# A change to a kernel

A Trainium2 kernel in raw Bass. Each change is traced through the code before it is run; then its result is given, and at the end why.

## The inputs

From the reference program:

~~~python
kernel_name = 'mk_dlrm_tower_d1_rec_r8_4a1598'
~~~

The reference program's inputs, by name, type and shape:

~~~text
r_dense_t: float32 [512, 256]
ids: int32 [512, 26]
tbl_0: float32 [1250, 64]
tbl_1: float32 [125000, 64]
tbl_2: float32 [125000, 64]
tbl_3: float32 [125000, 64]
tbl_4: float32 [1250, 64]
tbl_5: float32 [12500, 64]
tbl_6: float32 [1250, 64]
tbl_7: float32 [1000, 64]
tbl_8: float32 [12500, 64]
tbl_9: float32 [12500, 64]
tbl_10: float32 [1000, 64]
tbl_11: float32 [1000, 64]
tbl_12: float32 [1000, 64]
tbl_13: float32 [12500, 64]
tbl_14: float32 [1000, 64]
tbl_15: float32 [12500, 64]
tbl_16: float32 [12500, 64]
tbl_17: float32 [1250, 64]
tbl_18: float32 [1250, 64]
tbl_19: float32 [1250, 64]
tbl_20: float32 [1000, 64]
tbl_21: float32 [12500, 64]
tbl_22: float32 [1000, 64]
tbl_23: float32 [1250, 64]
tbl_24: float32 [1000, 64]
tbl_25: float32 [1000, 64]
W_top1: float32 [768, 512]
b_top1: float32 [512]
W_top2: float32 [512, 256]
b_top2: float32 [256]
W_top3: float32 [256, 1]
L0_rec_Wd: float32 [128, 256]
L0_rec_gd: float32 [128]
L0_rec_bd: float32 [128]
L0_rec_Ws: float32 [128, 64]
L0_rec_gs: float32 [128]
L0_rec_bs: float32 [128]
L0_rec_Wsi: float32 [32, 26]
L0_rec_gsi: float32 [32]
L0_rec_bsi: float32 [32]
L0_rec_Wl: float32 [512, 528]
L0_rec_gl: float32 [512]
L0_rec_bl: float32 [512]
~~~

## The kernel

This version passes the check below. Lines that stand in the diff are not repeated here, as marked.

~~~python
from contextlib import ExitStack
import concourse.bass as bass
from concourse import mybir
F32 = mybir.dt.float32
F32R = mybir.dt.float32r
BF16 = mybir.dt.bfloat16
I32 = mybir.dt.int32
ALU = mybir.AluOpType
ACT = mybir.ActivationFunctionType
AX_X = mybir.AxisListType.X
P = 128
B = 512
N = 26
D = 64
E = 128
PR = 32
DD = 256
MAXD, DIMS = 512, 384
H1, H2 = 512, 256
EPS = 1e-5
BB = P // PR
R = BB * N
GT = 4
GB = BB * GT
KS = 8
TB = GB * KS
TILES = B // TB
G_LAG, S_LAG, Y_LAG, YN_LAG, Z_LAG = 1, 2, 3, 4, 5
SPREAD, OUTPUTS, ZVAR, NORMALISE, LAYER1, LAYER2, LAYER3 = (9, 13), 15, 19, 20, 20, 22, 23
BACK = LAYER3 // KS
QC = 8
YW = PR + 2
NSPLIT = 9
# ... lines 34 to 40 stand in the diff
    return at
NPAR = _cols()
CC = {}
def _ccols():
    at = 0
    for name, width in [("ident", P), ("centre", P), ("ones", P), ("eps", 1), ("block", BB), ("mp", PR),
                        ("mq", QC * PR), ("split", 6)]:
        CC[name] = (at, at + width)
# ... lines 49 to 55 stand in the diff
        def sem(name):
# ... lines 57 to 64 stand in the diff
        wsc = sb("wsc", [P, P])
        wsg = sb("wsg", [P, P])
        wst = sb("wst", [P, P])
        wst_hi = sb("wst_hi", [P, P], F32R)
        wst_lo = sb("wst_lo", [P, P], F32R)
        gram = sb("gram", [P, P])
        wsic = sb("wsic", [P, PR])
# ... lines 72 to 92 stand in the diff
        evar = sb("evar", [R, 2, GT])
        estd = sb("estd", [R, 2, GT])
        erstd = sb("erstd", [R, 2, GT])
        embs = sb("embs", [R, 2, GT * D])
        smat = sb("smat", [P, 2, GB * PR], F32R)
        ysq = sb("ysq", [P, GB, PR])
        yvar = sb("yvar", [P, 2, GB])
        ystd = sb("ystd", [P, 2, GB])
        yrstd = sb("yrstd", [P, 2, GB])
        yn = sb("yn", [P, 2, GB, YW])
        zs = sb("zs", [P, B // GB, GT, YW])
        feat = sb("feat", [P, QC + 1, B])
        zsq = sb("zsq", [P, 4, TB])
        zstd = sb("zstd", [P, TB])
        zrstd = sb("zrstd", [P, TB])
        zn = sb("zn", [P, 3, TB])
        h1 = sb("h1", [P, 4, TB])
        h2 = sb("h2", [P, 2, TB])
        y_out = sb("y_out", [1, B])
        def pb(name):
            return ctx.enter_context(nc.psum_tensor(name, [P, 512], F32))
        ps_t, ps_g, ps_s, ps_z, ps_a, ps_b = (pb(f"ps_{n}") for n in "tgszab")
        ps_y = [pb(f"ps_y{n}") for n in range(2)]
        def pv(name, rows=P):
            a, b = COLS[name]
            return par[0:rows, a:b]
        def cv(name, rows=P):
            a, b = CC[name]
            return con[0:rows, a:b]
        ids_in, par_in, con_in, ws_in = sem("ids_in"), sem("par_in"), sem("con_in"), sem("ws_in")
        dense_in, wd_in, wl_in, w1_in, w2_in = sem("dense_in"), sem("wd_in"), sem("wl_in"), sem("w1_in"), sem("w2_in")
        emb_in = [sem(f"emb_in{k}") for k in range(KS)]
# ... lines 125 to 132 stand in the diff
        y_done, ysq_done, yvar_done, ystd_done = sem("y_done"), sem("ysq_done"), sem("yvar_done"), sem("ystd_done")
        prod_done, erstd_done, yrstd_done, zrstd_done = sem("prod_done"), sem("erstd_done"), sem("yrstd_done"), sem("zrstd_done")
        yn_done, z_done, zs_done = sem("yn_done"), sem("z_done"), sem("zs_done")
        feat_done, wl_done, zsq_done, zvar_done = sem("feat_done"), sem("wl_done"), sem("zsq_done"), sem("zvar_done")
        zstd_done, zn_done, l1_done, h1_done = sem("zstd_done"), sem("zn_done"), sem("l1_done"), sem("h1_done")
        l2_done, h2_done, l3_done, y_ready = sem("l2_done"), sem("h2_done"), sem("l3_done"), sem("y_ready")
        block = ctx.enter_context(nc.Block())
        def wait(eng, s, value):
            if not isinstance(value, int) or value > 0:
                eng.wait_ge(s, value)
        def has(s):
            return not isinstance(s, int) or 0 <= s < TILES * KS
        def at(s, n):
            return isinstance(s, int) and s == n
        def tile_work(i, k, works):
            for offset, work in works:
                t = i - offset // KS
                if offset % KS == k and (not isinstance(t, int) or 0 <= t < TILES):
                    work(t)
        def run_steps(eng, step):
            for i in range(BACK):
                for k in range(KS):
                    step(i, k)
            with eng.Fori(BACK, TILES) as i:
                for k in range(KS):
                    step(i, k)
            for i in range(TILES, TILES + BACK):
                for k in range(KS):
# ... lines 161 to 176 stand in the diff
            sp.dma_start(out, y_out[0:1, :]).then_inc(out_done, 16)
# ... lines 178 to 194 stand in the diff
                            bass.IndirectOffsetOnAxis(ap=idx[:, k, t:t + 1], axis=0)
                        ).then_inc(emb_in[k], 16)
            gather_tile(0)
            with pool.Fori(1, TILES) as i:
                gather_tile(i)
        @block.tensor
        def _(pe):
# ... lines 202 to 243 stand in the diff
                              feat[:, c, bass.ds(TB * t, TB)], start=c == 0, stop=c == QC)
                if o == 3:
                    last.then_inc(wl_done, 1)
            def zvar(t):
                pe.wait_ge(zsq_done, t + 1)
                wait(pe, y_ready, t)
                for o in range(4):
                    last = mm(ps_b[:, 0:TB], cv("ones"), zsq[:, o, :], start=o == 0, stop=o == 3)
# ... lines 252 to 258 stand in the diff
                        last = mm(ps_b[:, o * TB:(o + 1) * TB], w1[:, c, o * P:(o + 1) * P], rhs, start=c == 0, stop=c == 4)
                    if o == 3:
                        last.then_inc(l1_done, 1)
            def layer2(t):
                pe.wait_ge(h1_done, t + 1)
                pe.wait_ge(w2_in, 16)
                for o in range(2):
                    for c in range(4):
                        last = mm(ps_b[:, o * TB:(o + 1) * TB], w2[:, c, o * P:(o + 1) * P], h1[:, c, :],
                                  start=c == 0, stop=c == 3)
                last.then_inc(l2_done, 1)
            def layer3(t):
                pe.wait_ge(h2_done, t + 1)
                for c in range(2):
                    last = mm(ps_b[0:1, 2 * TB:3 * TB], par[:, COLS["w3"][0] + c:COLS["w3"][0] + c + 1], h2[:, c, :],
                              start=c == 0, stop=c == 1)
                last.then_inc(l3_done, 1)
            def step(i, k):
                s = KS * i + k
                if has(s):
                    pe.wait_ge(emb_in[k], 16 * GT * i + 16 * GT)
                    wait(pe, embt_done, s)
                    for h in range(2):
                        last = nc.tensor.transpose(ps_t[:, h * R:(h + 1) * R], emb[:, k, h * P:(h + 1) * P],
                                                   con[0:R, CC["ident"][0]:CC["ident"][0] + R])
# ... lines 284 to 289 stand in the diff
                        last = mm(ps_g[0:R, h * P:(h + 1) * P], embt[:, slot, h * R:(h + 1) * R], gram[:, :],
                                  start=True, stop=True)
# ... lines 292 to 297 stand in the diff
                        last = mm(ps_s[:, h * P:(h + 1) * P], embs[:, slot, h * P:(h + 1) * P],
                                  fold[:, :, :], start=True, stop=True)
# ... lines 300 to 305 stand in the diff
                    mm(ps_y[slot][:, :], wst_hi[:, :], smat[:, slot, :], start=False, stop=False)
                    mm(ps_y[slot][:, :], wst_lo[:, :], smat[:, slot, :], start=False, stop=True).then_inc(y_done, 1)
                g, slot = s - Z_LAG, (k - Z_LAG) % 2
                if has(g):
                    pe.wait_ge(yn_done, g + 1)
                    wait(pe, zs_done, g)
                    for b in range(GB):
                        j, r = b % BB, b // BB
                        last = mm(ps_z[j * PR:(j + 1) * PR, r * YW:(r + 1) * YW], yn[:, slot, b, 0:PR], yn[:, slot, b, :],
                                  start=True, stop=True)
                    last.then_inc(z_done, 1)
# ... lines 317 to 335 stand in the diff
            def deviation(t):
                act.wait_ge(zvar_done, t + 1)
                nc.scalar.activation(zstd[:, :], ps_b[:, 0:TB], ACT.Sqrt, bias=eps(P), scale=1.0 / MAXD).then_inc(zstd_done, 1)
            def relu1(t):
                act.wait_ge(l1_done, t + 1)
                for o in range(4):
                    last = nc.scalar.activation(h1[:, o, :], ps_b[:, o * TB:(o + 1) * TB], ACT.Relu, bias=b1f[:, o:o + 1])
                last.then_inc(h1_done, 1)
            def relu2(t):
                act.wait_ge(l2_done, t + 1)
                for o in range(2):
                    last = nc.scalar.activation(h2[:, o, :], ps_b[:, o * TB:(o + 1) * TB], ACT.Relu,
                                                bias=par[:, COLS["b2"][0] + o:COLS["b2"][0] + o + 1])
                last.then_inc(h2_done, 1)
            def result(t):
                act.wait_ge(l3_done, t + 1)
                nc.scalar.activation(y_out[0:1, bass.ds(TB * t, TB)], ps_b[0:1, 2 * TB:3 * TB], ACT.Copy).then_inc(y_ready, 1)
            def step(i, k):
                s = KS * i + k
                if has(s):
                    act.wait_ge(t_done, s + 1)
                    wait(act, quad_done, s - 1)
                    nc.scalar.activation(embt[:, k % 2, :], ps_t[:, 0:2 * R], ACT.Copy).then_inc(embt_done, 1)
                g, slot = s - YN_LAG, (k - YN_LAG) % 2
                if has(g):
                    act.wait_ge(yvar_done, g + 1)
                    nc.scalar.activation(ystd[:, slot, :], yvar[:, slot, :], ACT.Sqrt, bias=eps(P), scale=1.0 / PR).then_inc(ystd_done, 1)
                g, slot = s - S_LAG, (k - S_LAG) % 2
                if has(g):
                    act.wait_ge(s_done, g + 1)
                    wait(act, y_done, g - 1)
                    for h in range(2):
                        nc.scalar.activation(smat[0:D, slot, h * 2 * P:(h + 1) * 2 * P], ps_s[h * D:(h + 1) * D, 0:2 * P],
                                             ACT.Copy).then_inc(smat_hi, 1)
                g, slot = s - G_LAG, (k - G_LAG) % 2
                if has(g):
                    act.wait_ge(evar_done, g + 1)
                    nc.scalar.activation(estd[:, slot, :], evar[:, slot, :], ACT.Sqrt, bias=eps(R), scale=1.0 / E).then_inc(estd_done, 1)
                g, slot = s - Y_LAG, (k - Y_LAG) % 2
                if has(g):
                    act.wait_ge(y_done, g + 1)
                    wait(act, yvar_done, g)
                    nc.scalar.activation(ysq[:, :, :], ps_y[slot][:, :], ACT.Square).then_inc(ysq_done, 1)
                tile_work(i, k, ((ZVAR, square_z), (LAYER3, relu2)))
                g = s - Z_LAG
                if has(g):
# ... lines 382 to 387 stand in the diff
            v = nc.vector
            links = [0]
            def link(ins):
# ... lines 391 to 474 stand in the diff
                dst = feat[:, :, bass.ds(TB * t + TB // 2 * half, TB // 2)].rearrange("p c (m j) -> p c m j", j=BB)
                for u in range(4):
                    n = QC + 1 if u < 2 else QC
                    for j in range(BB):
                        last = v.tensor_copy(dst[u * PR:(u + 1) * PR, 0:n, :, j],
                                             src[j * PR:(j + 1) * PR, u:u + 4 * (n - 1) + 1:4, :])
                last.then_inc(feat_done, 1)
            def normalise(t):
                dve.wait_ge(zstd_done, t + 1)
                v.reciprocal(zrstd[:, :], zstd[:, :]).then_inc(zrstd_done, 1)
                dve.wait_ge(zrstd_done, t + 1)
                v.tensor_tensor(zn[:, :, :], ps_a[:, 0:3 * TB].rearrange("p (o b) -> p o b", b=TB),
                                zrstd[:, :].unsqueeze(1).to_broadcast([P, 3, TB]), ALU.mult).then_inc(zn_done, 1)
            def step(i, k):
                s = KS * i + k
                g, slot, ring = s - G_LAG, (k - G_LAG) % 2, (k - G_LAG) % KS
                rows = emb[:, ring, :].rearrange("p (t d) -> p t d", d=D)
                if has(g):
                    dve.wait_ge(quad_done, g + 1)
                    v.tensor_tensor(prod[:, :, :], ps_g[0:R, 0:GT * D].rearrange("p (t d) -> p t d", d=D), rows, ALU.mult).then_inc(prod_done, 1)
                    dve.wait_ge(prod_done, g + 1)
                    v.reduce_sum(evar[:, slot, :], prod[:, :, :], AX_X).then_inc(evar_done, 1)
                g, slot = s - YN_LAG, (k - YN_LAG) % 2
                if has(g):
# ... lines 499 to 504 stand in the diff
                                    yrstd[:, slot, :].unsqueeze(2).to_broadcast([P, GB, PR]), ALU.mult).then_inc(yn_done, 1)
                g, slot = s - S_LAG, (k - S_LAG) % 2
                if has(g):
                    for h in range(2):
                        dve.wait_ge(smat_hi, 2 * g + h + 1)
                        part = smat[:, slot, h * 2 * P:(h + 1) * 2 * P]
                        last = v.tensor_tensor(part[D:2 * D, :], ps_s[h * D:(h + 1) * D, 0:2 * P], part[0:D, :].bitcast(F32), ALU.subtract)
                    last.then_inc(smat_lo, 1)
                g, slot = s - G_LAG, (k - G_LAG) % 2
                if has(g):
                    dve.wait_ge(estd_done, g + 1)
                    v.reciprocal(erstd[:, slot, :], estd[:, slot, :]).then_inc(erstd_done, 1)
                    dve.wait_ge(erstd_done, g + 1)
                    wait(dve, s_done, g - 1)
                    v.tensor_tensor(embs[:, slot, :].rearrange("p (t d) -> p t d", d=D), rows,
                                    erstd[:, slot, :].unsqueeze(2).to_broadcast([R, GT, D]), ALU.mult).then_inc(embs_done, 1)
                tile_work(i, k, ((NORMALISE, normalise),))
                g, slot = s - Y_LAG, (k - Y_LAG) % 2
                if has(g):
# ... lines 524 to 535 stand in the diff
    import concourse.bacc as bacc
    from concourse.bass_utils import run_bass_kernel_spmd as run
    a = {n: np.asarray(x) for n, x in inputs.items()}
    tables = [a[f"tbl_{n}"] for n in range(N)]
    starts = np.concatenate([[0], np.cumsum([t.shape[0] for t in tables])[:-1]]).astype(np.int32)
    def cols(x, n):
        return x.reshape(n, P).T
    par = np.zeros((P, NPAR), np.float32)
    def put(name, x):
        c0, c1 = COLS[name]
        par[:x.shape[0], c0:c1] = x
    gsi, bsi = a["L0_rec_gsi"], a["L0_rec_bsi"]
    put("wsi", np.tile(a["L0_rec_Wsi"].T, (BB, 1)))
    put("gs", cols(a["L0_rec_gs"], 1))
    put("gd", cols(a["L0_rec_gd"], 1))
# ... lines 551 to 557 stand in the diff
    put("b1", cols(a["b_top1"], 4))
    put("b2", cols(a["b_top2"], 2))
    put("w3", cols(a["W_top3"][:, 0], 2))
    put("bs", np.tile(a["L0_rec_bs"], (NSPLIT, 1)))
    con = np.zeros((P, NCON), np.float32)
    rows = np.arange(P)
    def const(name, x):
        c0, c1 = CC[name]
        con[:x.shape[0], c0:c1] = x
    const("ident", np.eye(P))
    const("centre", np.eye(P) - 1.0 / E)
    const("ones", np.ones((P, P)))
    const("eps", np.full((P, 1), EPS))
    const("block", rows[:R, None] // N == np.arange(BB))
    const("mp", rows[:, None] % PR == np.arange(PR))
    const("mq", (rows[:, None, None] // PR + 4 * np.arange(QC)[:, None] == np.arange(PR)).reshape(P, -1))
    const("split", np.concatenate([rows[:NSPLIT, None] // 3 == np.arange(3), rows[:NSPLIT, None] % 3 == np.arange(3)], 1))
    wl = np.zeros((4, PR, QC, MAXD), np.float32)
    wlt = a["L0_rec_Wl"].T
    for p in range(PR):
        for q in range(p):
            wl[q % 4, p, q // 4] = wlt[(p + 1) * p // 2 + q + 1]
    wx = wlt[[(p + 1) * p // 2 for p in range(PR)]]
# ... lines 581 to 588 stand in the diff
        "wd": a["L0_rec_Wd"].T.reshape(2, P, E).transpose(1, 0, 2),
        "dense": a["r_dense_t"].T.reshape(2, P, B).transpose(1, 0, 2),
        "wl": wl.reshape(P, QC, MAXD),
        "wx": wx,
        "w1": np.concatenate([w1[:DIMS], w1[MAXD:]]).reshape(5, P, H1).transpose(1, 0, 2),
        "w2": a["W_top2"].reshape(4, P, H2).transpose(1, 0, 2),
    }
    arrays = {n: np.ascontiguousarray(x) for n, x in arrays.items()}
    nc = bacc.Bacc("TRN2", target_bir_lowering=False, num_devices=1)
    args = [nc.dram_tensor(f"in_{n}", x.shape, mybir.dt.from_np(x.dtype), kind="ExternalInput").ap() for n, x in arrays.items()]
    out = nc.dram_tensor("out", (1, B), F32, kind="ExternalOutput").ap()
    dlrm_program(nc, *args, out)
    r = run(nc, [{f"in_{n}": x for n, x in arrays.items()}], core_ids=[0])
    return r.results[0]["out"].reshape(B, 1)
~~~

## The check

Each version is built for the chip and then run in the instruction-level simulator with its race detector on. The run must end, and the outputs must be finite and agree with the reference within bounds. A version can fail by a data race, a semaphore race, a deadlock, NaN or inf, wrong values, a read of memory that it has not written, or a refusal by the build. The simulator fills memory that was never written with NaN and refuses most reads of bytes that still belong to an earlier tile.

## Change 1, to the kernel above

~~~diff
--- before.py
+++ after.py
@@ -34,7 +34,7 @@
 COLS = {}
 def _cols():
     at = 0
-    for name, width in [("wsi", PR), ("gs", 1), ("gd", 1), ("bd", 1), ("gp", 1), ("bp", 1), ("gq", QC),
+    for name, width in [("wsi", PR), ("gs", 1), ("gd", 1), ("bd", 1), ("gp", 1), ("bp", 1), ("gq", QC + 1),
                         ("bq", QC), ("gl", 3), ("bl", 3), ("b1", 4), ("b2", 2), ("w3", 2), ("bs", E)]:
         COLS[name] = (at, at + width)
         at += width
@@ -49,7 +49,7 @@
         at += width
     return at
 NCON = _ccols()
-def dlrm_program(nc, table, ids, base, par_d, con_d, ws_d, wd_d, dense_d, wl_d, wx_d, w1_d, w2_d, out):
+def dlrm_program(nc, table, ids, par_d, con_d, ws_d, wd_d, dense_d, wl_d, wx_d, w1_d, w2_d, out):
     with ExitStack() as ctx:
         def sb(name, shape, dt=F32):
             return ctx.enter_context(nc.sbuf_tensor(name, shape, dt))
@@ -57,8 +57,7 @@
             return ctx.enter_context(nc.semaphore(name))
         par = sb("par", [P, NPAR])
         con = sb("con", [P, NCON])
-        idx_all = sb("idx_all", [R, B // BB], I32)
-        idx_base = sb("idx_base", [R, 1], I32)
+        idx_all = sb("idx_all", [R, B // BB + 1], I32)
         idx = sb("idx", [R, KS, GT], I32)
         pace = sb("pace", [R, 1], I32)
         ws2 = sb("ws2", [P, P])
@@ -72,21 +71,31 @@
         fold = sb("fold", [R, BB, PR])
         wd = sb("wd", [P, 2, E])
         dense = sb("dense", [P, 2, B])
+        wl_raw = sb("wl_raw", [P, QC + 1, MAXD])
         wl = sb("wl", [P, QC + 1, MAXD])
         w1 = sb("w1", [P, 5, H1])
         w2 = sb("w2", [P, 4, H2])
         bs_row = sb("bs_row", [NSPLIT, E], BF16)
         sw_row = sb("sw_row", [NSPLIT, GB, PR], BF16)
-        split_b = sb("split_b", [NSPLIT, 3, E], BF16)
-        split_s = sb("split_s", [NSPLIT, 3, PR], BF16)
-        split_f = sb("split_f", [NSPLIT, 4, E])
-        mean = sb("mean", [P, 16])
-        gg = sb("gg", [P, QC])
+        split_in = sb("split_in", [NSPLIT, E + PR])
+        split_rest = sb("split_rest", [NSPLIT, 2, E + PR])
+        split_part = sb("split_part", [NSPLIT, 3, E + PR], BF16)
+        split_sel = sb("split_sel", [NSPLIT, 2, E + PR])
+        mean = sb("mean", [P, 8])
+        wl_mean = sb("wl_mean", [P, QC + 1])
+        wl_bias = sb("wl_bias", [P, QC + 1])
+        wl_pass = sb("wl_pass", [P, MAXD])
+        fold_mean = sb("fold_mean", [P, 4])
+        gg = sb("gg", [P, QC + 1])
         sel = sb("sel", [P, QC, PR + 1])
         sel2 = sb("sel2", [P, QC, PR])
         b1f = sb("b1f", [P, 4])
         xt = sb("xt", [P, B])
-        xsq = sb("xsq", [P, B])
+        xrow = sb("xrow", [P, 4, E])
+        xsq = sb("xsq", [P, E])
+        xvar = sb("xvar", [P, 4])
+        xstd = sb("xstd", [P, 4])
+        xrstd = sb("xrstd", [P, 4])
         emb = sb("emb", [R, KS, GT * D])
         embt = sb("embt", [P, 2, 2 * R])
         prod = sb("prod", [R, GT, D])
@@ -125,8 +134,16 @@
         out_done = sem("out_done")
         idx_done = sem("idx_done")
         cleared = sem("cleared")
-        set_pe, set_dve, set_act = sem("set_pe"), sem("set_dve"), sem("set_act")
         chain = sem("chain")
+        ones_set, table_warm = sem("ones_set"), sem("table_warm")
+        wsc_mm, gram_mm, wst_mm, sw_mm = sem("wsc_mm"), sem("gram_mm"), sem("wst_mm"), sem("sw_mm")
+        fold_done = sem("fold_done")
+        wsic_done, wsc_done, wsg_done = sem("wsic_done"), sem("wsc_done"), sem("wsg_done")
+        wd_done, group_weights, rows_done = sem("wd_done"), sem("group_weights"), sem("rows_done")
+        x_mm, xvar_done, xstd_done, xrow_done = sem("x_mm"), sem("xvar_done"), sem("xstd_done"), sem("xrow_done")
+        xt_mm, xt_done, xsum_mm, xsum_done = sem("xt_mm"), sem("xt_done"), sem("xsum_mm"), sem("xsum_done")
+        sel_done, fold_mm, wsum_done, wl_bias_done = sem("sel_done"), sem("fold_mm"), sem("wsum_done"), sem("wl_bias_done")
+        wl_scaled, wl_folded, bias1_mm, w1_done = sem("wl_scaled"), sem("wl_folded"), sem("bias1_mm"), sem("w1_done")
         t_done, embt_done, quad_done, evar_done = sem("t_done"), sem("embt_done"), sem("quad_done"), sem("evar_done")
         estd_done, embs_done, s_done = sem("estd_done"), sem("embs_done"), sem("s_done")
         smat_hi, smat_lo = sem("smat_hi"), sem("smat_lo")
@@ -161,16 +178,15 @@
                     step(i, k)
         @block.sync
         def _(sp):
-            sp.dma_start(idx_base[:, :], base).then_inc(ids_in, 16)
             sp.dma_start(idx_all[:, :], ids).then_inc(ids_in, 16)
+            sp.dma_start(ws2[:, :], ws_d).then_inc(ws_in, 16)
             sp.dma_start(con[:, :], con_d).then_inc(con_in, 16)
             sp.dma_start(par[:, :], par_d).then_inc(par_in, 16)
-            sp.dma_start(ws2[:, :], ws_d).then_inc(ws_in, 16)
             sp.dma_start(wd[:, :, :], wd_d).then_inc(wd_in, 16)
             sp.dma_start(dense[:, :, :], dense_d).then_inc(dense_in, 16)
-            sp.dma_start(wl[:, 0:QC, :], wl_d).then_inc(wl_in, 16)
-            sp.wait_ge(cleared, 1)
-            sp.dma_start(wl[0:PR, QC, :], wx_d).then_inc(wl_in, 16)
+            sp.dma_start(wl_raw[:, 0:QC, :], wl_d).then_inc(wl_in, 16)
+            sp.wait_ge(cleared, 2)
+            sp.dma_start(wl_raw[0:PR, QC, :], wx_d).then_inc(wl_in, 16)
             sp.dma_start(w1[:, :, :], w1_d).then_inc(w1_in, 16)
             sp.dma_start(w2[:, :, :], w2_d).then_inc(w2_in, 16)
             sp.wait_ge(y_ready, TILES)
@@ -178,17 +194,20 @@
             sp.wait_ge(out_done, 16)
         @block.gpsimd
         def _(pool):
-            nc.gpsimd.memset(wl[:, QC, :], 0.0).then_inc(cleared, 1)
-            pool.wait_ge(ids_in, 32)
+            nc.gpsimd.memset(gram[:, :], 0.0).then_inc(cleared, 1)
+            nc.gpsimd.memset(wl_raw[:, QC, :], 0.0).then_inc(cleared, 1)
+            nc.gpsimd.memset(feat[:, QC, :], 0.0).then_inc(cleared, 1)
+            pool.wait_ge(ids_in, 16)
+            base = idx_all[:, B // BB:B // BB + 1]
             def gather_tile(i):
                 for k in range(KS):
                     if k % 4 == 0:
                         wait(pool, embs_done, KS * i - KS + k + 4)
                         nc.gpsimd.tensor_tensor(idx[:, k:k + 4, :].rearrange("p k t -> p (k t)"),
                                                 idx_all[:, bass.ds(KS * GT * i + k * GT, 4 * GT)],
-                                                idx_base[:, 0:1].to_broadcast([R, 4 * GT]), ALU.add).then_inc(idx_done, 1)
+                                                base.to_broadcast([R, 4 * GT]), ALU.add).then_inc(idx_done, 1)
                         pool.wait_ge(idx_done, 2 * i + k // 4 + 1)
-                        nc.gpsimd.tensor_tensor(pace[:, :], idx_base[:, :], idx_base[:, :], ALU.add)
+                        nc.gpsimd.tensor_tensor(pace[:, :], base, base, ALU.add)
                     for t in range(GT):
                         nc.gpsimd.indirect_dma_start(
                             emb[:, k, t * D:(t + 1) * D], None, table,
@@ -202,42 +221,57 @@
             mm = nc.tensor.matmul
             pe.wait_ge(con_in, 16)
             pe.wait_ge(ws_in, 16)
-            mm(ps_t[:, 0:P], cv("centre"), ws2[:, :], start=True, stop=True).then_inc(set_pe, 1)
-            pe.wait_ge(set_dve, 1)
-            mm(ps_g[:, 0:P], wsc[:, :], wsc[:, :], start=True, stop=True).then_inc(set_pe, 1)
-            pe.wait_ge(set_dve, 2)
-            nc.tensor.transpose(ps_s[:, 0:P], wsg[:, :], cv("ident")).then_inc(set_pe, 1)
-            pe.wait_ge(set_dve, 3)
+            mm(ps_t[:, 0:P], cv("centre"), ws2[:, :], start=True, stop=True).then_inc(wsc_mm, 1)
+            pe.wait_ge(wsc_done, 1)
+            mm(ps_g[:, 0:P], wsc[:, :], wsc[:, :], start=True, stop=True).then_inc(gram_mm, 1)
+            pe.wait_ge(wsg_done, 1)
+            nc.tensor.transpose(ps_s[:, 0:P], wsg[:, :], cv("ident")).then_inc(wst_mm, 1)
+            pe.wait_ge(wsic_done, 1)
             mm(ps_z[0:NSPLIT, 0:PR], con[0:N, CC["ones"][0]:CC["ones"][0] + NSPLIT], wsic[0:N, :],
-               start=True, stop=True).then_inc(set_pe, 1)
-            pe.wait_ge(set_dve, 4)
-            pe.wait_ge(dense_in, 16)
-            for c in range(2):
-                last = mm(ps_y[0][:, :], wd[:, c, :], dense[:, c, :], start=c == 0, stop=c == 1)
-            last.then_inc(set_pe, 1)
-            pe.wait_ge(set_act, 1)
-            mm(ps_a[:, :], cv("ones"), xsq[:, :], start=True, stop=True).then_inc(set_pe, 1)
-            pe.wait_ge(set_dve, 5)
-            mm(ps_b[0:1, :], con[:, CC["ones"][0]:CC["ones"][0] + 1], xt[:, :], start=True, stop=True).then_inc(set_pe, 1)
-            pe.wait_ge(set_dve, 6)
-            def weights():
-                pe.wait_ge(set_dve, 7)
-                for c in range(QC):
-                    last = mm(ps_a[0:PR + 1, :], sel[:, c, :], wl[:, c, :], start=c == 0, stop=c == QC - 1)
-                last.then_inc(set_pe, 1)
-                mm(ps_b[0:1, :], par[0:PR, COLS["bp"][0]:COLS["bp"][1]], wl[0:PR, QC, :], start=True, stop=True).then_inc(set_pe, 1)
-            def bias1():
-                pe.wait_ge(set_dve, 8)
+               start=True, stop=True).then_inc(sw_mm, 1)
+            def x_project():
+                pe.wait_ge(wd_done, 1)
+                pe.wait_ge(dense_in, 16)
+                for m in range(4):
+                    for c in range(2):
+                        last = mm(ps_a[:, m * E:(m + 1) * E], dense[:, c, m * P:(m + 1) * P], wd[:, c, :],
+                                  start=c == 0, stop=c == 1)
+                last.then_inc(x_mm, 1)
+            def x_transpose():
+                pe.wait_ge(xrow_done, 1)
+                for m in range(4):
+                    last = nc.tensor.transpose(ps_b[:, m * P:(m + 1) * P], xrow[:, m, :], cv("ident"))
+                last.then_inc(xt_mm, 1)
+            def x_sum():
+                pe.wait_ge(xt_done, 1)
+                mm(ps_b[0:1, :], con[:, CC["ones"][0]:CC["ones"][0] + 1], xt[:, :], start=True, stop=True).then_inc(xsum_mm, 1)
+            def fold_bsi(chunks):
+                if chunks[0] == 0:
+                    pe.wait_ge(sel_done, 1)
+                    pe.wait_ge(wl_in, 32)
+                for c in chunks:
+                    last = mm(ps_a[0:PR + 1, :], sel[:, c, :], wl_raw[:, c, :], start=c == 0, stop=c == QC - 1)
+                if c == QC - 1:
+                    last.then_inc(fold_mm, 1)
+                    pe.wait_ge(xsum_done, 1)
+                    mm(ps_b[0:1, :], par[0:PR, COLS["bp"][0]:COLS["bp"][1]], wl_raw[0:PR, QC, :],
+                       start=True, stop=True).then_inc(fold_mm, 1)
+            def fold_bl():
+                pe.wait_ge(wl_folded, 1)
                 pe.wait_ge(w1_in, 16)
                 for o in range(4):
                     for c in range(3):
                         last = mm(ps_a[:, o:o + 1], w1[:, c, o * P:(o + 1) * P],
                                   par[:, COLS["bl"][0] + c:COLS["bl"][0] + c + 1], start=c == 0, stop=c == 2)
-                last.then_inc(set_pe, 1)
+                last.then_inc(bias1_mm, 1)
+            first_steps = {0: x_project, 1: x_transpose, 3: x_sum, 10: fold_bl,
+                           **{4 + n: (lambda n=n: fold_bsi((2 * n, 2 * n + 1))) for n in range(4)}}
             def outputs(t, o):
                 if o == 0:
                     pe.wait_ge(feat_done, 2 * t + 2)
-                    pe.wait_ge(set_dve, 8)
+                    pe.wait_ge(wl_scaled, QC + 1)
+                    pe.wait_ge(wl_folded, 1)
+                    pe.wait_ge(w1_done, 1)
                     wait(pe, zn_done, t)
                 for c in range(QC + 1):
                     last = mm(ps_a[:, o * TB:(o + 1) * TB], wl[:, c, o * P:(o + 1) * P],
@@ -252,7 +286,6 @@
                 last.then_inc(zvar_done, 1)
             def layer1(t, outs):
                 pe.wait_ge(zn_done, t + 1)
-                pe.wait_ge(set_dve, 9)
                 for o in outs:
                     for c in range(5):
                         rhs = zn[:, c, :] if c < 3 else dense[:, c - 3, bass.ds(TB * t, TB)]
@@ -284,6 +317,8 @@
                     last.then_inc(t_done, 1)
                 g, slot = s - G_LAG, (k - G_LAG) % 2
                 if has(g):
+                    if at(g, 0):
+                        pe.wait_ge(group_weights, 1)
                     pe.wait_ge(embt_done, g + 1)
                     wait(pe, prod_done, g)
                     for h in range(2):
@@ -292,6 +327,8 @@
                     last.then_inc(quad_done, 1)
                 g, slot = s - S_LAG, (k - S_LAG) % 2
                 if has(g):
+                    if at(g, 0):
+                        pe.wait_ge(fold_done, 1)
                     pe.wait_ge(embs_done, g + 1)
                     wait(pe, smat_lo, g)
                     for h in range(2):
@@ -300,6 +337,8 @@
                     last.then_inc(s_done, 1)
                 g, slot = s - Y_LAG, (k - Y_LAG) % 2
                 if has(g):
+                    if at(g, 0):
+                        pe.wait_ge(rows_done, 1)
                     pe.wait_ge(smat_lo, g + 1)
                     wait(pe, yn_done, g - 1)
                     mm(ps_y[slot][:, :], bs_row[:, :], sw_row[:, :, :], start=True, stop=False)
@@ -317,19 +356,40 @@
                 tile_work(i, k, [(OUTPUTS + o, lambda t, o=o: outputs(t, o)) for o in range(4)]
                           + [(ZVAR, zvar), (LAYER1, lambda t: layer1(t, (0, 1))), (LAYER1 + 1, lambda t: layer1(t, (2, 3))),
                              (LAYER2, layer2), (LAYER3, layer3)])
-                if at(s, 2):
-                    weights()
-                elif at(s, 5):
-                    bias1()
+                if isinstance(s, int) and s in first_steps:
+                    first_steps[s]()
             run_steps(pe, step)
         @block.scalar
         def _(act):
             def eps(rows):
                 return con[0:rows, CC["eps"][0]:CC["eps"][1]]
-            act.wait_ge(set_pe, 5)
-            nc.scalar.activation(xsq[:, :], ps_y[0][:, :], ACT.Square).then_inc(set_act, 1)
-            act.wait_ge(set_pe, 6)
-            nc.scalar.activation(xsq[:, :], ps_a[:, :], ACT.Sqrt, bias=eps(P), scale=1.0 / E).then_inc(set_act, 1)
+            act.wait_ge(ones_set, 1)
+            nc.scalar.activation(xstd[:, 0:1], yn[:, 0, 0, PR + 1:PR + 2], ACT.Sqrt).then_inc(table_warm, 1)
+            def x_variance():
+                act.wait_ge(x_mm, 1)
+                for m in range(4):
+                    nc.scalar.activation(xsq[:, :], ps_a[:, m * E:(m + 1) * E], ACT.Square,
+                                         accum_out=xvar[:, m:m + 1]).then_inc(xvar_done, 1)
+                    act.wait_ge(xvar_done, m + 1)
+                act.wait_ge(table_warm, 1)
+                nc.scalar.activation(xstd[:, :], xvar[:, :], ACT.Sqrt, bias=eps(P), scale=1.0 / E).then_inc(xstd_done, 1)
+            def x_affine():
+                act.wait_ge(xt_mm, 1)
+                nc.scalar.activation(xt[:, :], ps_b[:, :], ACT.Identity, bias=pv("bd"), scale=pv("gd")).then_inc(xt_done, 1)
+            def wl_sums(chunks):
+                act.wait_ge(wl_in, 32)
+                for c in chunks:
+                    wait(act, wsum_done, c)
+                    nc.scalar.activation(wl_pass[:, :], wl_raw[:, c, :], ACT.Copy, accum_out=wl_mean[:, c:c + 1]).then_inc(wsum_done, 1)
+            def wl_scale(chunks):
+                act.wait_ge(wl_bias_done, 1)
+                for c in chunks:
+                    rows = P if c < QC else PR
+                    nc.scalar.activation(wl[0:rows, c, :], wl_raw[0:rows, c, :], ACT.Identity,
+                                         bias=wl_bias[0:rows, c:c + 1], scale=gg[0:rows, c:c + 1]).then_inc(wl_scaled, 1)
+            first_steps = {0: x_variance, 1: x_affine,
+                           2: lambda: wl_sums((0, 1, 2)), 3: lambda: wl_sums((3, 4, 5)), 4: lambda: wl_sums((6, 7, 8)),
+                           6: lambda: wl_scale((0, 1, 2)), 7: lambda: wl_scale((3, 4, 5)), 8: lambda: wl_scale((6, 7, 8))}
             def square_z(t):
                 act.wait_ge(wl_done, t + 1)
                 nc.scalar.activation(zsq[:, :, :], ps_a[:, 0:4 * TB], ACT.Square).then_inc(zsq_done, 1)
@@ -382,6 +442,8 @@
                     act.wait_ge(z_done, g + 1)
                     nc.scalar.activation(zs[:, bass.ds(g, 1), :, :], ps_z[:, 0:GT * YW], ACT.Copy).then_inc(zs_done, 1)
                 tile_work(i, k, ((ZVAR, deviation), (LAYER1 + 1, relu1), (LAYER3, result)))
+                if isinstance(s, int) and s in first_steps:
+                    first_steps[s]()
             run_steps(act, step)
         @block.vector
         def _(dve):
@@ -391,84 +453,91 @@
                 links[0] += 1
                 ins.then_inc(chain, 1)
                 dve.wait_ge(chain, links[0])
-            v.memset(gram[:, :], 0.0)
-            v.memset(yn[:, :, :, :], 1.0)
-            link(v.memset(feat[:, QC, :], 0.0))
-            link(v.memset(feat[2 * PR:2 * PR + 1, QC, :], 1.0))
+            v.memset(yn[:, :, :, PR + 1], 1.0).then_inc(ones_set, 1)
             dve.wait_ge(par_in, 16)
-            dve.wait_ge(con_in, 16)
+            dve.wait_ge(wsc_mm, 1)
+            v.tensor_copy(wsc[:, :], ps_t[:, 0:P]).then_inc(wsc_done, 1)
+            v.tensor_scalar(wsg[:, :], ps_t[:, 0:P], pv("gs"), None, ALU.mult).then_inc(wsg_done, 1)
             link(v.reduce_sum(mean[:, 0:1], pv("wsi"), AX_X))
             link(v.tensor_scalar(mean[:, 1:2], mean[:, 0:1], 1.0 / PR, None, ALU.mult))
-            link(v.tensor_scalar(wsic[:, :], pv("wsi"), mean[:, 1:2], None, ALU.subtract))
-            link(v.tensor_tensor(fold[:, :, :], wsic[0:R, :].unsqueeze(1).to_broadcast([R, BB, PR]),
-                                 cv("block", R).unsqueeze(2).to_broadcast([R, BB, PR]), ALU.mult))
-            dve.wait_ge(set_pe, 1)
-            v.tensor_copy(wsc[:, :], ps_t[:, 0:P]).then_inc(set_dve, 1)
-            v.tensor_scalar(wsg[:, :], ps_t[:, 0:P], pv("gs"), None, ALU.mult).then_inc(set_dve, 1)
-            v.tensor_copy(mean[:, 15:16], mean[:, 1:2]).then_inc(set_dve, 1)
+            v.tensor_scalar(wsic[:, :], pv("wsi"), mean[:, 1:2], None, ALU.subtract).then_inc(wsic_done, 1)
+            dve.wait_ge(gram_mm, 1)
+            dve.wait_ge(cleared, 1)
+            for h in range(2):
+                last = v.tensor_copy(gram[h * D:(h + 1) * D, h * D:(h + 1) * D], ps_g[h * D:(h + 1) * D, h * D:(h + 1) * D])
+            last.then_inc(group_weights, 1)
+            dve.wait_ge(wsic_done, 1)
+            dve.wait_ge(con_in, 16)
+            v.tensor_tensor(fold[:, :, :], wsic[0:R, :].unsqueeze(1).to_broadcast([R, BB, PR]),
+                            cv("block", R).unsqueeze(2).to_broadcast([R, BB, PR]), ALU.mult).then_inc(fold_done, 1)
             dve.wait_ge(wd_in, 16)
             link(v.reduce_sum(mean[:, 2:4], wd[:, :, :], AX_X))
             link(v.tensor_scalar(mean[:, 4:6], mean[:, 2:4], 1.0 / E, None, ALU.mult))
             for c in range(2):
                 last = v.tensor_scalar(wd[:, c, :], wd[:, c, :], mean[:, 4 + c:5 + c], None, ALU.subtract)
-            last.then_inc(set_dve, 1)
-            dve.wait_ge(set_pe, 3)
-            for h in range(2):
-                v.tensor_copy(gram[h * D:(h + 1) * D, h * D:(h + 1) * D], ps_g[h * D:(h + 1) * D, h * D:(h + 1) * D])
-            link(v.tensor_copy(wst[:, :], ps_s[:, 0:P]))
-            link(v.tensor_copy(wst_hi[:, :], wst[:, :]))
-            v.tensor_tensor(wst_lo[:, :], wst[:, :], wst_hi[:, :].bitcast(F32), ALU.subtract)
-            dve.wait_ge(set_pe, 4)
-            link(v.tensor_copy(split_f[:, 3, 0:PR], ps_z[0:NSPLIT, 0:PR]))
-            for src, parts, width, m0, dst in ((pv("bs", NSPLIT), split_b, E, 0, split_f[:, 2, :]),
-                                               (split_f[:, 3, 0:PR], split_s, PR, 3, split_f[:, 2, 0:PR])):
-                rest = split_f[:, 0, 0:width]
-                link(v.tensor_copy(parts[:, 0, :], src))
-                link(v.tensor_tensor(rest, src, parts[:, 0, :], ALU.subtract))
-                link(v.tensor_copy(parts[:, 1, :], rest))
-                link(v.tensor_tensor(split_f[:, 1, 0:width], rest, parts[:, 1, :], ALU.subtract))
-                link(v.tensor_copy(parts[:, 2, :], split_f[:, 1, 0:width]))
-                mask = cv("split", NSPLIT)
-                link(v.tensor_scalar(dst, parts[:, 0, :], mask[:, m0:m0 + 1], None, ALU.mult))
-                link(v.scalar_tensor_tensor(rest, parts[:, 1, :], mask[:, m0 + 1:m0 + 2], dst, ALU.mult, ALU.add))
-                link(v.scalar_tensor_tensor(dst, parts[:, 2, :], mask[:, m0 + 2:m0 + 3], rest, ALU.mult, ALU.add))
-                if m0 == 0:
-                    link(v.tensor_copy(bs_row[:, :], dst))
-                else:
-                    link(v.tensor_copy(sw_row[:, :, :], dst.unsqueeze(1).to_broadcast([NSPLIT, GB, PR])))
-            dve.wait_ge(set_act, 2)
-            link(v.reciprocal(xsq[:, :], xsq[:, :]))
-            link(v.tensor_tensor(xt[:, :], ps_y[0][:, :], xsq[:, :], ALU.mult))
-            v.tensor_scalar(xt[:, :], xt[:, :], pv("gd"), pv("bd"), ALU.mult, ALU.add).then_inc(set_dve, 1)
-            dve.wait_ge(set_pe, 7)
-            v.tensor_copy(feat[3 * PR:3 * PR + 1, QC, :], ps_b[0:1, :]).then_inc(set_dve, 1)
-            def weights1():
-                dve.wait_ge(wl_in, 32)
-                link(v.reduce_sum(mean[:, 0:QC + 1], wl[:, :, :], AX_X))
-                link(v.tensor_scalar(mean[:, 0:QC + 1], mean[:, 0:QC + 1], 1.0 / MAXD, None, ALU.mult))
-                for c in range(QC + 1):
-                    v.tensor_scalar(wl[:, c, :], wl[:, c, :], mean[:, c:c + 1], None, ALU.subtract)
+            last.then_inc(wd_done, 1)
+            dve.wait_ge(wst_mm, 1)
+            link(v.tensor_copy(wst_hi[:, :], ps_s[:, 0:P]))
+            v.tensor_tensor(wst_lo[:, :], ps_s[:, 0:P], wst_hi[:, :].bitcast(F32), ALU.subtract)
+            v.tensor_copy(split_in[:, 0:E], pv("bs", NSPLIT))
+            dve.wait_ge(sw_mm, 1)
+            link(v.tensor_copy(split_in[:, E:E + PR], ps_z[0:NSPLIT, 0:PR]))
+            link(v.tensor_copy(split_part[:, 0, :], split_in[:, :]))
+            link(v.tensor_tensor(split_rest[:, 0, :], split_in[:, :], split_part[:, 0, :], ALU.subtract))
+            link(v.tensor_copy(split_part[:, 1, :], split_rest[:, 0, :]))
+            link(v.tensor_tensor(split_rest[:, 1, :], split_rest[:, 0, :], split_part[:, 1, :], ALU.subtract))
+            link(v.tensor_copy(split_part[:, 2, :], split_rest[:, 1, :]))
+            mask = cv("split", NSPLIT)
+            sides = ((slice(0, E), 0), (slice(E, E + PR), 3))
+            for cols_, m in sides:
+                last = v.tensor_scalar(split_sel[:, 0, cols_], split_part[:, 0, cols_], mask[:, m:m + 1], None, ALU.mult)
+            link(last)
+            for n in range(2):
+                for cols_, m in sides:
+                    last = v.scalar_tensor_tensor(split_sel[:, 1 - n, cols_], split_part[:, 1 + n, cols_],
+                                                  mask[:, m + 1 + n:m + 2 + n], split_sel[:, n, cols_], ALU.mult, ALU.add)
+                link(last)
+            v.tensor_copy(bs_row[:, :], split_sel[:, 0, 0:E])
+            v.tensor_copy(sw_row[:, :, :], split_sel[:, 0, E:E + PR].unsqueeze(1).to_broadcast([NSPLIT, GB, PR])).then_inc(rows_done, 1)
+            def x_normalise():
+                dve.wait_ge(xstd_done, 1)
+                link(v.reciprocal(xrstd[:, :], xstd[:, :]))
+                v.tensor_tensor(xrow[:, :, :], ps_a[:, :].rearrange("p (m e) -> p m e", e=E),
+                                xrstd[:, :].unsqueeze(2).to_broadcast([P, 4, E]), ALU.mult).then_inc(xrow_done, 1)
+            def select():
                 mp = cv("mp").unsqueeze(1).to_broadcast([P, QC, PR])
                 mq = cv("mq").rearrange("p (c m) -> p c m", c=QC)
                 bq = pv("bq")
                 v.tensor_scalar(gg[:, :], pv("gq"), pv("gp"), None, ALU.mult)
-                link(v.tensor_tensor(sel2[:, :, :], mp, bq.unsqueeze(2).to_broadcast([P, QC, PR]), ALU.mult))
+                v.tensor_scalar(sel[:, :, PR], bq, pv("bp"), float(E), ALU.mult, ALU.mult)
+                v.tensor_tensor(sel2[:, :, :], mp, bq.unsqueeze(2).to_broadcast([P, QC, PR]), ALU.mult)
                 link(v.tensor_scalar(sel[:, :, 0:PR], mq, pv("bp"), None, ALU.mult))
-                v.tensor_scalar(sel[:, :, PR], bq, pv("bp"), float(E), ALU.mult, ALU.mult)
-                v.tensor_tensor(sel[:, :, 0:PR], sel[:, :, 0:PR], sel2[:, :, :], ALU.add).then_inc(set_dve, 1)
-            def weights2():
-                dve.wait_ge(set_pe, 9)
-                for c in range(QC):
-                    v.tensor_scalar(wl[:, c, :], wl[:, c, :], gg[:, c:c + 1], None, ALU.mult)
-                v.tensor_scalar(wl[0:PR, QC, :], wl[0:PR, QC, :], pv("gp", PR), None, ALU.mult)
-                v.tensor_scalar(wl[PR:2 * PR, QC, :], ps_a[0:PR, :], pv("gp", PR), None, ALU.mult)
-                v.tensor_copy(wl[2 * PR:2 * PR + 1, QC, :], ps_a[PR:PR + 1, :])
-                v.tensor_copy(wl[3 * PR:3 * PR + 1, QC, :], ps_b[0:1, :]).then_inc(set_dve, 1)
-            def weights3():
-                dve.wait_ge(set_pe, 10)
+                v.tensor_tensor(sel[:, :, 0:PR], sel[:, :, 0:PR], sel2[:, :, :], ALU.add).then_inc(sel_done, 1)
+            def sum_feature():
+                dve.wait_ge(xsum_mm, 1)
+                dve.wait_ge(cleared, 3)
+                v.memset(feat[2 * PR:2 * PR + 1, QC, :], 1.0)
+                v.tensor_copy(feat[3 * PR:3 * PR + 1, QC, :], ps_b[0:1, :]).then_inc(xsum_done, 1)
+            def wl_biases():
+                dve.wait_ge(wsum_done, QC + 1)
+                link(v.tensor_tensor(wl_bias[:, :], wl_mean[:, :], gg[:, :], ALU.mult))
+                v.tensor_scalar(wl_bias[:, :], wl_bias[:, :], -1.0 / MAXD, None, ALU.mult).then_inc(wl_bias_done, 1)
+            def folded_weights():
+                dve.wait_ge(fold_mm, 2)
+                v.memset(wl[PR:PR + 32, QC, :], 0.0)
+                v.memset(wl[2 * PR:P, QC, :], 0.0)
+                v.reduce_sum(fold_mean[0:PR + 1, 0:1], ps_a[0:PR + 1, :], AX_X)
+                link(v.reduce_sum(fold_mean[0:1, 1:2], ps_b[0:1, :], AX_X))
+                link(v.tensor_scalar(fold_mean[0:PR + 1, 2:4], fold_mean[0:PR + 1, 0:2], 1.0 / MAXD, None, ALU.mult))
+                v.tensor_scalar(wl[PR:2 * PR, QC, :], ps_a[0:PR, :], fold_mean[0:PR, 2:3], pv("gp", PR), ALU.subtract, ALU.mult)
+                v.tensor_scalar(wl[2 * PR:2 * PR + 1, QC, :], ps_a[PR:PR + 1, :], fold_mean[PR:PR + 1, 2:3], None, ALU.subtract)
+                v.tensor_scalar(wl[3 * PR:3 * PR + 1, QC, :], ps_b[0:1, :], fold_mean[0:1, 3:4], None, ALU.subtract).then_inc(wl_folded, 1)
+            def layer1_weights():
+                dve.wait_ge(bias1_mm, 1)
                 for c in range(3):
                     v.tensor_scalar(w1[:, c, :], w1[:, c, :], par[:, COLS["gl"][0] + c:COLS["gl"][0] + c + 1], None, ALU.mult)
-                v.tensor_tensor(b1f[:, :], ps_a[:, 0:4], pv("b1"), ALU.add).then_inc(set_dve, 1)
+                v.tensor_tensor(b1f[:, :], ps_a[:, 0:4], pv("b1"), ALU.add).then_inc(w1_done, 1)
+            first_steps = {0: x_normalise, 2: select, 4: sum_feature, 5: wl_biases, 8: folded_weights, 11: layer1_weights}
             def spread(t, half):
                 wait(dve, zs_done, KS * t + 4 * (half + 1))
                 src = zs[:, bass.ds(KS * t + 4 * half, 4), :, :].rearrange("p k r c -> p c (k r)")
@@ -499,6 +568,8 @@
                     dve.wait_ge(ystd_done, g + 1)
                     wait(dve, z_done, g - 1)
                     v.reciprocal(yrstd[:, slot, :], ystd[:, slot, :]).then_inc(yrstd_done, 1)
+                    if at(g, 0):
+                        dve.wait_ge(xt_done, 1)
                     v.tensor_copy(yn[:, slot, :, PR], xt[:, bass.ds(GB * g, GB)])
                     dve.wait_ge(yrstd_done, g + 1)
                     v.tensor_tensor(yn[:, slot, :, 0:PR], ps_y[slot][:, :].rearrange("p (g q) -> p g q", q=PR),
@@ -524,12 +595,8 @@
                     dve.wait_ge(ysq_done, g + 1)
                     v.reduce_sum(yvar[:, slot, :], ysq[:, :, :], AX_X).then_inc(yvar_done, 1)
                 tile_work(i, k, [(SPREAD[half], lambda t, half=half: spread(t, half)) for half in range(2)])
-                if at(s, 1):
-                    weights1()
-                elif at(s, 3):
-                    weights2()
-                elif at(s, 6):
-                    weights3()
+                if isinstance(s, int) and s in first_steps:
+                    first_steps[s]()
             run_steps(dve, step)
 def kernel(**inputs):
     import numpy as np
@@ -551,7 +618,7 @@
     put("bd", cols(a["L0_rec_bd"], 1))
     put("gp", np.tile(gsi, 4)[:, None])
     put("bp", np.tile(bsi, 4)[:, None])
-    put("gq", np.repeat(gsi.reshape(QC, 4).T, PR, axis=0))
+    put("gq", np.concatenate([np.repeat(gsi.reshape(QC, 4).T, PR, axis=0), np.ones((P, 1), np.float32)], axis=1))
     put("bq", np.repeat(bsi.reshape(QC, 4).T, PR, axis=0))
     put("gl", cols(a["L0_rec_gl"][:DIMS], 3))
     put("bl", cols(a["L0_rec_bl"][:DIMS], 3))
@@ -581,8 +648,8 @@
     w1 = a["W_top1"]
     arrays = {
         "table": np.concatenate(tables, axis=0),
-        "ids": a["ids"].reshape(B // GB, 2, 2, R).transpose(3, 0, 2, 1).reshape(R, B // BB),
-        "base": np.tile(starts, BB)[:, None],
+        "ids": np.concatenate([a["ids"].reshape(B // GB, 2, 2, R).transpose(3, 0, 2, 1).reshape(R, B // BB),
+                               np.tile(starts, BB)[:, None]], axis=1),
         "par": par,
         "con": con,
         "ws": np.concatenate([a["L0_rec_Ws"]] * 2, axis=1),
~~~

### Trace

1. The hunks in diff order.
 - `gq` widens to QC+1 = 9 columns in `COLS`.
 - `base` leaves the argument list; `idx_all` gains column B // BB = 128, and `idx_base` goes.
 - SBUF adds `wl_raw`, `split_in/rest/part/sel`, `wl_mean`, `wl_bias`, `wl_pass`, `fold_mean [P,4]`, `xrow`, `xvar`, `xstd`, `xrstd`; `mean` shrinks to 8 columns.
 - `set_pe/set_dve/set_act` become one semaphore per event.
 - SP: `wl_d` and `wx_d` now load `wl_raw`, the second after `cleared >= 2`.
 - Pool: three memsets (`gram`, `wl_raw[:,QC]`, `feat[:,QC]`), and the base taken from column 128.
 - PE: setup in ps_t, ps_g, ps_s, ps_z; the x and fold work moves into steps 0 to 10 on ps_a and ps_b, with waits at g = 0.
 - ACT: table warm-up, x variance, affine, wl sums and scaling.
 - DVE: reordered setup, and first steps 0, 2, 4, 5, 8, 11.
 - Host: `gq` gets a column of ones; `ids` carries the bases.

2. Index path. Is the base column loaded before use? Host `ids` is [R,128] joined with [R,1], so 129 columns, matching `idx_all`. One DMA gives `ids_in` 16, and Pool waits `ids_in, 16`. The last gather slice ends at column 128, short of the base. Closed.

3. Setup chain.
 - PE waits `wsc_done`, `wsg_done` and `wsic_done`, each with one producer.
 - DVE waits `wsc_mm` before reading ps_t, and `gram_mm` and `cleared >= 1` before filling the diagonal blocks of `gram`. Pool's first memset is `gram`, so 1 means `gram` is clear.
 - ps_t is next written by PE at step 0, after `wsg_done`. ps_g is next written after `group_weights`. ps_s follows `embs_done`, which comes after the whole DVE setup. ps_z follows `yn_done`. Reuse is ordered in all four banks.

4. Does dropping the full memset of `yn` leave bytes unwritten? `yn` has YW = 34 columns. The memset writes column 33, `v.tensor_copy(yn[:, slot, :, PR], xt...)` writes 32, and the multiply writes 0:32 with `yn_done`. The warm-up reads only column 33 after `ones_set`. All 34 columns are covered.

5. Split arithmetic. `split_sel` index 0 is masked part 0; n=0 writes index 1 from part 1, and n=1 writes index 0 from part 2. Both sides end in index 0, where `bs_row` and `sw_row` read. Each pass ends in `link`, so the dependent reads wait. The widths E=128 and PR=32 fill all 160 columns.

6. The x path, run by hand.
 - PE step 0: four groups of two matmuls into ps_a, then `x_mm`. Each group finishes before the next `start`, so the clearing of bits that the Trainium skill's PSUM page describes cannot break an open group.
 - ACT step 0: `xvar_done` goes 1 to 4 with a wait after each, then `xstd_done`. The warm-up write of `xstd[:,0:1]` is ordered by `table_warm`.
 - DVE step 0: reads ps_a after `xstd_done`, then `xrow_done`.
 - PE step 1 transposes into ps_b; ACT step 1 makes `xt`; PE step 3 rewrites ps_b after `xt_done`.
 Is there a cycle? PE step 0 needs `wd_done` from DVE setup, whose PE inputs all come from PE setup. ACT raises `embt_done` 1 before `x_variance`. No cycle appears.

7. wl path.
 - `wl_raw[:,QC,:]` is zeroed, then SP waits `cleared, 2`, loads rows 0:32, and readers wait `wl_in, 32`, the sum of both loads.
 - ACT steps 2 to 4 raise `wsum_done` to 9; DVE step 5 waits QC+1 = 9 and writes `wl_bias`; ACT steps 6 to 8 write `wl` and raise `wl_scaled` to 9.
 - `gg[:, 8]` is 1 times `gp`, so chunk 8 is scaled as before. scale*raw + bias equals gg*(raw - mean): the algebra holds.
 - For chunk 8 ACT writes only rows 0:32; DVE memsets 32:64 and 64:128. Every row has a writer.

8. Fold. PE steps 4 to 7 accumulate c = 0..7 in ps_a after `sel_done`. At c = 7 `fold_mm` becomes 1; PE then waits `xsum_done`, so DVE has read ps_b, and the ps_b matmul makes it 2. Using raw weights and subtracting the mean of the folded row afterwards is linear, hence equivalent. `outputs` first uses ps_a at step 15, later than `fold_bl` at 10 and `w1_done` at 11.

9. `folded_weights`, DVE step 8, new buffer `fold_mean`. Which rows does each column get?
 - `v.reduce_sum(fold_mean[0:PR + 1, 0:1], ps_a[0:PR + 1, :], AX_X)` writes column 0, rows 0 to 32.
 - `v.reduce_sum(fold_mean[0:1, 1:2], ps_b[0:1, :], AX_X)` writes column 1, row 0 only.
 - `v.tensor_scalar(fold_mean[0:PR + 1, 2:4], fold_mean[0:PR + 1, 0:2], ...)` reads columns 0 and 1 on rows 0 to 32.
 So column 1 on rows 1 to 32 is read. Does anything else write it? `fold_mean` is named in the diff only here and at its allocation, and no memset covers it. The 32 values are untouched memory, which the simulator holds as NaN.

10. Does that NaN reach the output? The products land in column 3, rows 1 to 32. The consumers read `fold_mean[0:PR, 2:3]`, `fold_mean[PR:PR + 1, 2:3]` and `fold_mean[0:1, 3:4]`. Only row 0 of column 3 is used, and it is written. The final numbers would be right; the offence is the read itself.

11. Remaining places. `feat[:,QC]` rows 64 and 96 are written after `cleared >= 3`. The three `cleared` increments come from Pool in one order. `xt` is read at g = 0 after `xt_done`. `layer1` loses `set_dve` 9, but `outputs` at o = 0 waits `w1_done` earlier on the PE queue. SBUF growth is mostly `wl_raw`, 9*512*4 = 18432 bytes, with no sign of nearing the limit.

12. Weighing. Ordering, counts and bank reuse close. One fault stands on every schedule: at DVE step 8 the scaling of `fold_mean[0:PR + 1, 0:2]` takes in 32 elements that nothing wrote. Since the check names a read of unwritten memory as a failure, the forecast is that the run stops there; NaN on the way is the nearest alternative label. A pass remains possible only if an unused lane is not examined.

Verdict before the run: it reads memory that it has not written, or goes out of bounds (chance of passing: 12 in 100).

### Result

The version read memory that it had not written, or went out of bounds.

~~~text
RuntimeError: Attempt to read data for sbuf tensor fold_mean (id: 36) accessed memory that's partially uninitialized
~~~

## Trying a fix

Step 9 of the trace found this fault: the message names `fold_mean` as partially uninitialized, which fits column 1, rows 1 to 32, inside the scaling's input. The repair scales column 0 on `PR + 1` rows and column 1 on row 0 only, so no filler value is needed.

~~~diff
--- before.py
+++ after.py
@@ -529,5 +529,6 @@
                 v.reduce_sum(fold_mean[0:PR + 1, 0:1], ps_a[0:PR + 1, :], AX_X)
                 link(v.reduce_sum(fold_mean[0:1, 1:2], ps_b[0:1, :], AX_X))
-                link(v.tensor_scalar(fold_mean[0:PR + 1, 2:4], fold_mean[0:PR + 1, 0:2], 1.0 / MAXD, None, ALU.mult))
+                v.tensor_scalar(fold_mean[0:PR + 1, 2:3], fold_mean[0:PR + 1, 0:1], 1.0 / MAXD, None, ALU.mult)
+                link(v.tensor_scalar(fold_mean[0:1, 3:4], fold_mean[0:1, 1:2], 1.0 / MAXD, None, ALU.mult))
                 v.tensor_scalar(wl[PR:2 * PR, QC, :], ps_a[0:PR, :], fold_mean[0:PR, 2:3], pv("gp", PR), ALU.subtract, ALU.mult)
                 v.tensor_scalar(wl[2 * PR:2 * PR + 1, QC, :], ps_a[PR:PR + 1, :], fold_mean[PR:PR + 1, 2:3], None, ALU.subtract)
~~~

Each scaling now reads only what a `reduce_sum` wrote, and the three consumers find columns 2 and 3 written on every row they read. The first scaling has no increment and relies on the linked one behind it on the same engine, as the first `reduce_sum` already does. `links` still rises once here, so no count shifts. A second fault in later steps, hidden by the early stop, is the main risk; the traced waits and bank reuse make it unlikely. Chance of passing: 85 in 100.

The patched version passed the check.

The pass confirms that the unwritten read is gone and that no second fault was hidden behind it in the simulator; the patched version was not run on a chip. Each scaling now reads only written elements. Every value that the program goes on to use is computed as before the patch, so the patch satisfies the check and changes no result. It adds no wait and gives up no part of the change, at the price of one more Vector instruction. The printed code shows no other place to mend.

## Why change 1 failed

The rule that decides the case comes from the check and the message: a source operand of a Vector scaling like this one with any unwritten element is refused, even if its product is unused. Before the change one `reduce_sum` wrote `mean[:, 0:QC + 1]` on all rows, and the scaling read exactly that rectangle.

On a chip only the checker's objection remains. The scaling works element by element, so column 1 reaches only column 3, and the Trainium skill's page on the Vector engine makes each partition lane independent along the free dimension, so stale values in column 1, rows 1 to 32 stay in column 3 on those rows and reach no used result. Not run on a chip.

The trace in hindsight. Step 9 decided it, by setting the rows that each reduction writes against the whole source operand of the scaling. Step 10 holds too: column 3 is used on row 0 only. The pass of the patched version, which differs only in the split scaling, supports the closures in steps 2 to 8 for the simulator.

To carry over. For each instruction that reads a new scratch buffer, compare its whole source rectangle with what earlier instructions wrote, and not only the elements used later. Writers with different row counts in neighbouring columns, as here, are one way to leave a gap.
